# A change to a kernel

A Trainium2 kernel in raw Bass. Each change is traced through the code before it is run; then its result is given, and at the end why.

## The inputs

The reference program's inputs, by name, type and shape:

~~~text
x: float32 [16, 256, 256]
cond_512: float32 [16, 128]
L0_cond_k_aff_w: float32 [256, 128]
L0_cond_k_aff_b: float32 [256]
L0_cond_k_w: float32 [256, 256]
L0_cond_k_b: float32 [256]
L0_cond_o_aff_w: float32 [256, 128]
L0_cond_o_aff_b: float32 [256]
L0_cond_o_w: float32 [256, 256]
L0_cond_o_b: float32 [256]
L1_cond_weight: float32 [256, 256]
L1_cond_bias: float32 [256]
L1_cond_affine_w: float32 [256, 128]
L1_cond_affine_b: float32 [256]
L2_cond_down_project: float32 [256, 64]
L2_cond_down_gamma: float32 [128, 64]
L2_cond_down_beta: float32 [128, 64]
L2_cond_up_project: float32 [64, 256]
L2_cond_up_gamma: float32 [128, 256]
L2_cond_up_beta: float32 [128, 256]
L3_cond_W_dec: float32 [128, 7710]
L3_cond_b_dec: float32 [7710]
L3_cond_V: float32 [30, 256]
~~~

## The kernel

This version passes the check below. Parts that the changes do not touch are left out, as marked.

~~~python
from collections import namedtuple
from contextlib import ExitStack
import concourse.bass as bass
from concourse import mybir
ALU = mybir.AluOpType
ACT = mybir.ActivationFunctionType
AX_X = mybir.AxisListType.X
F32 = mybir.dt.float32
BF16 = mybir.dt.bfloat16
P = 128
LAYERS = 3
NEG = -1e30
EPS = 1e-8
# ... lines 14 to 16 left out
Step = namedtuple("Step", "i par uses")
def following(s):
    return Step(s.i + 1, 1 - s.par, s.uses + s.par)
# ... lines 20 to 27 left out
def cond_resid_kernel(nc, x, cond, ka_w, ka_b, k_w, k_b, oa_w, oa_b, o_w, o_b, w1, b1, la_w, la_b,
                      down, dgamma, dbeta, up, ugamma, ubeta, w_dec, b_dec, v_mat, out):
    B, N, F = x.shape
    S = cond.shape[1]
    H = 16
    D = F // H
    KC = F // P
    RANK = v_mat.shape[0]
    HID = down.shape[1]
    NB = 2
    T = NB * N
    STEPS = B // NB
    Q = T // P
# ... lines 41 to 43 left out
    GC = G // CH
    GAIN = 1.0 / float(S) ** 0.5
    PLACED = len(LEFT_PARTS) + len(RIGHT_PARTS)
    NDEC = w_dec.shape[1]
    UCH = 16
    assert (B, N, F, S, D, KC, XT * H) == (16, 256, 256, P, 16, 2, P) and NDEC == (F + 1) * RANK
    x_rows = x.rearrange("b n f -> (b n) f")
    out_rows = out.rearrange("b n f -> (b n) f")
    rows_dram = nc.dram_tensor("rows_dram", (B, 2 * HID + 2 * F), F32, kind="Internal").ap()
    u_dram = nc.dram_tensor("u_dram", (B, UCH * 512), F32, kind="Internal").ap()
    keys_dram = nc.dram_tensor("keys_dram", (2, 4, H, 2, D, G), F32, kind="Internal").ap()
    with ExitStack() as ctx:
        def sb(name, shape, dt=F32):
            return ctx.enter_context(nc.sbuf_tensor(name, shape, dt))
        def sem(name):
            return ctx.enter_context(nc.semaphore(name))
        ident = sb("ident", [P, P])
        cond_t = sb("cond_t", [P, 32])
        table_a = sb("table_a", [P, STEPS, 8])
        table_c = sb("table_c", [P, STEPS, 17])
        cur_a = sb("cur_a", [P, 8])
        cur_c = sb("cur_c", [P, 2, 17])
        w_t = sb("w_t", [P, LAYERS, KC, F])
        down_sb = sb("down_sb", [P, KC, HID])
        up_pad = sb("up_pad", [P, NB, F])
        v_pad = sb("v_pad", [P, NB, F])
        u_all = sb("u_all", [P, B, KC, RANK])
        biases = sb("biases", [P, 9, KC])
        eps_t = sb("eps_t", [P, 96])
        b_dec_t = sb("b_dec_t", [P, KC, RANK])
        ybias = sb("ybias", [P, STEPS])
        b_dec_c = sb("b_dec_c", [P, 1])
        mask = sb("mask", [P, 2, T], BF16)
        style = sb("style", [P, 6, B])
        style2 = sb("style2", [P, 6, B])
        x_in = sb("x_in", [P, 2, Q, F])
# ... lines 80 to 88 left out
        diag = sb("diag", [P, 2, GC, P])
# ... lines 90 to 101 left out
        w_mod = [sb(f"w_mod{n}", [P, NB, KC, F]) for n in range(LAYERS)]
# ... lines 103 to 109 left out
        raw_w = raw[:, 0:1536].rearrange("p (l k f) -> p l k f", l=LAYERS, k=KC)
        w_sq = raw[:, 1536:3072].rearrange("p (l k f) -> p l k f", l=LAYERS, k=KC)
        raw_a = raw[:, 3072:3840].rearrange("p (l k s) -> p l k s", l=LAYERS, k=KC)
        raw_c = raw[:, 3840:3968]
        aff_t = z[:, :, :, :].rearrange("p a g c -> p (a g c)")[:, 0:768].rearrange("p (l f) -> p l f", l=LAYERS)
        gb = x3[:, :, :].rearrange("p k t -> p (k t)")
        gamma_beta = gb[:, 0:640]
        row_sb = z_t[:, :, :, :].rearrange("p a g c -> p (a g c)")[:, 0:640]
        o_w_perm = y[:, :, :].rearrange("p k t -> p (k t)")[:, 0:512].rearrange("p (o c i) -> p o c i", o=KC, c=KC)
        w_dec_sb = gram[:, 1].rearrange("p a h t -> p (a h t)").bitcast(F32)[:, 0:NDEC]
        u_sb = o_rows[:, :, :, :].rearrange("p h x g -> p (h x g)").rearrange("p (k n) -> p k n", n=512)
        psum = ctx.enter_context(nc.psum_tensor("psum", [P, 8, 512], F32))
# ... lines 122 to 129 stand in the diff
        st_u = sem("st_u")
        ld_u = sem("ld_u")
# ... lines 132 to 138 left out
        ident_1 = sem("ident_1")
        pads_done = sem("pads_done")
        mask_base = sem("mask_base")
        mask_done = sem("mask_done")
        ld_mask = [sem(f"ld_mask{p}") for p in range(2)]
# ... lines 144 to 149 stand in the diff
        su_rows = sem("su_rows")
        su_rows_ev = sem("su_rows_ev")
        su_st = sem("su_st")
        su_dem = sem("su_dem")
        su_var = sem("su_var")
        su_sqrt = sem("su_sqrt")
        su_tab = sem("su_tab")
        su_u = sem("su_u")
        su_u_ev = sem("su_u_ev")
        su_o0 = sem("su_o0")
        su_uadd = sem("su_uadd")
        cur_a_set = sem("cur_a_set")
        wk_done = sem("wk_done")
# ... lines 163 to 199 left out
        y3_done = sem("y3_done")
        c6_mm = sem("c6_mm")
# ... lines 202 to 208 stand in the diff
            body(Step(0, 0, 0), "XSB")
            body(Step(1, 1, 0), "XKSBC")
            with eng.Fori(0, (STEPS - 4) // 2) as m:
                body(Step(2 * m + 2, 0, m + 1), "XKSBC")
                body(Step(2 * m + 3, 1, m + 1), "XKSBC")
            body(Step(STEPS - 2, 0, STEPS // 2 - 1), "KSBC")
            body(Step(STEPS - 1, 1, STEPS // 2 - 1), "BC")
            body(Step(STEPS, 0, STEPS // 2), "C")
        @block.sync
# ... lines 218 to 255 stand in the diff
                        sp.dma_start(dst, u_sb[32 * c:32 * c + B, :, :]).then_inc(st_u, 16)
                    else:
# ... lines 258 to 263 stand in the diff
                        src = u_dram[:, c * P * RANK:(c + 1) * P * RANK].rearrange("b (p k) -> p b k", k=RANK)
                        sp.dma_start(u_all[:, :, c, :], src).then_inc(ld_u, 16)
                    for b in range(NB):
                        src = u_dram.rearrange("(s b) n -> b n s", b=NB)[b][F * RANK:(F + 1) * RANK, :]
                        sp.dma_start(ybias[64 * b:64 * b + RANK, :], src).then_inc(ld_u, 16)
            def gates(s):
                used, first = held(sp, 2 * s.i, NB * s.i)
                rows = rows_dram[bass.ds(first, NB), :]
                wait(sp, gate_mul, used)
                sp.dma_start(down_row[:, :, :, :].rearrange("p b a h -> p b (a h)"),
                             rows[:, 0:2 * HID].unsqueeze(0).to_broadcast([P, NB, 2 * HID])).then_inc(ld_gate, 16)
                gamma, beta = rows[:, 2 * HID:2 * HID + F], rows[:, 2 * HID + F:2 * HID + 2 * F]
                sp.dma_start(up_row[:, :], gamma.unsqueeze(1).to_broadcast([NB, HID, F])).then_inc(ld_gate, 16)
                for b in range(NB):
                    sp.dma_start(beta_pad[HID * b:HID * (b + 1), b, :], beta[b:b + 1, :].to_broadcast([HID, F]))\
                        .then_inc(ld_gate, 16)
            def mask_rows(par):
                for side in range(2):
                    sp.dma_start(gram[96:98, par, side],
                                 mask[96:98, side, :].unsqueeze(1).to_broadcast([2, H, T]))\
                        .then_inc(ld_mask[par], 16)
# ... lines 285 to 294 stand in the diff
                    mask_rows(1)
                for c, done in (("h", h_done), ("m", m_done), ("l", l_done)):
                    sp.wait_ge(done, split)
                    for side, order in enumerate((LEFT_PARTS, RIGHT_PARTS)):
                        for g, o in enumerate(order):
# ... lines 300 to 305 stand in the diff
                    .then_inc(ld_keys[a.par], 16)
            def load_x(a):
                first, used = held(sp, a.i * T, 2 * (a.i - 1))
                rows = x_rows[bass.ds(first, T), :].rearrange("(q p) f -> p q f", p=P)
                wait(sp, xt_mm, used)
                sp.dma_start(x_in[:, a.par], rows).then_inc(ld_x[a.par], 16)
            def body(s, stages):
# ... lines 313 to 316 left out
                if "B" in stages:
                    sp.wait_ge(o_ev, CH * (s.i + 1))
                    for t in range(CH):
                        sp.dma_start(o_t[:, :, t].rearrange("p k x g -> p k (x g)"),
                                     o_rows[32 * t:32 * t + D].rearrange("p h x g -> p h (x g)")).then_inc(ld_o, 16)
                    gates(s)
                if "C" in stages:
                    c = preceding(s)
                    first, ready = held(sp, c.i * T, 2 * (c.i + 1))
# ... lines 326 to 337 stand in the diff
        @block.gpsimd
        def _(pool):
            pool.memset(ident[:, :], 0.0).then_inc(ident_0, 1)
            pool.wait_ge(ident_0, 1)
            pool.affine_select(out=ident[:, :], in_=ident[:, :], compare_op=ALU.not_equal, fill=1.0,
                               base=0, pattern=[[-1, P]], channel_multiplier=1).then_inc(ident_1, 1)
            pool.memset(cond_t[:, :], 0.0).then_inc(pads_done, 1)
            pool.memset(v_pad[:, :, :], 0.0).then_inc(pads_done, 1)
            pool.memset(b_dec_c[:, :], 0.0).then_inc(pads_done, 1)
            pool.memset(ybias[:, :], 0.0).then_inc(pads_done, 1)
            pool.memset(u_pad[:, :, :, :], 0.0).then_inc(pads_done, 1)
            pool.memset(beta_pad[:, :, :], 0.0).then_inc(pads_done, 1)
            pool.memset(up_pad[:, :, :], 0.0).then_inc(pads_done, 1)
            left, right = (mask[96:98, side, :].rearrange("p (t g) -> p t g", t=2) for side in range(2))
            pool.wait_ge(pads_done, 7)
            pool.memset(left, 1.0).then_inc(mask_base, 1)
            pool.memset(right, 0.0).then_inc(mask_base, 1)
            pool.wait_ge(mask_base, 2)
# ... lines 356 to 364 stand in the diff
                b = n % 2
                pool.tensor_tensor(z[:, b], z[:, b], row_inv[:, b, :].unsqueeze(2).to_broadcast([P, GC, 32]),
                                   ALU.mult).then_inc(norm_done, 1)
            def residue(a):
                pool.wait_ge(h_done, a.i + 1)
                wait(pool, l_done, a.i)
                pool.tensor_tensor(rest[:, :, :], keys[:, :, :], part["h"][:, :, :], ALU.subtract)\
                    .then_inc(r1_done, 1)
            def modulate(n, c, col, done):
                styles = cur_c[:, c.par, col:col + 4].rearrange("p (k b) -> p b k", b=NB)
                pool.tensor_tensor(w_mod[n][:, :, :, :], w_t[:, n].unsqueeze(1).to_broadcast([P, NB, KC, F]),
                                   styles.unsqueeze(3).to_broadcast([P, NB, KC, F]), ALU.mult).then_inc(done, 1)
            def modulate_low_rank(c):
# ... lines 378 to 386 left out
                for b in range(NB):
                    beta = down_row[:, b, 1, :].unsqueeze(1).to_broadcast([P, KC, HID])
                    mul = pool.tensor_tensor(w_down[:, b], w_down[:, b], beta, ALU.add)
                mul.then_inc(gate_mul, 1)
                pool.tensor_tensor(w_up_pad[:, :, :], w_up_pad[:, :, :], beta_pad[:, :, :], ALU.add)\
                    .then_inc(gate_mul, 1)
            def body(s, stages):
                c = preceding(s)
# ... lines 395 to 403 stand in the diff
                                       b_dec_t[:, :, :].rearrange("p c k -> p (c k)").unsqueeze(1)
                                       .to_broadcast([P, B, KC * RANK]).rearrange("p b (c k) -> p b c k", c=KC),
                                       ALU.add).then_inc(su_uadd, 1)
                if "C" in stages:
                    modulate_low_rank(c)
# ... lines 409 to 438 stand in the diff
                wait(act, res_done, 2 * a.i)
# ... lines 440 to 446 stand in the diff
                    act.wait_ge(r1_done, a.i)
                    act.wait_ge(h_done, a.i)
                act.wait_ge(cur_a_set, a.i + 1)
                for c in range(KC):
                    act.wait_ge(k_mm, 2 * a.i + c + 1)
                    for b in range(NB):
                        t = slice(N * b, N * (b + 1))
                        act.activation(keys[:, c, t], pa[:, c, t], ACT.Identity, bias=biases[:, 3, c:c + 1],
                                       scale=cur_a[:, 4 + 2 * c + b:5 + 2 * c + b]).then_inc(keys_ev, 1)
            def exponent(s, n):
                act.wait_ge(z_done, CH * s.i + n + 1)
                b = n % 2
                act.activation(z[:, b], z[:, b], ACT.Exp, scale=D ** -0.5).then_inc(exp_done, 1)
            def spread_diagonal(s, n):
                act.wait_ge(zt_done, CH * s.i + n + 1)
                wait(act, av_mm, CH * s.i + n - 1)
                if isinstance(s.i, int) and s.i == 0 and n == 0:
                    act.wait_ge(diag_zero, 1)
                b = n % 2
                for q in range(4):
                    r = slice(32 * q, 32 * q + 32)
                    act.activation(diag[r, b, :, r], z_t[r, b], ACT.Copy).then_inc(diag_done, 1)
            def body(s, stages):
# ... lines 470 to 481 stand in the diff
                    for o in range(KC):
                        act.wait_ge(c2_mm, 2 * c.i + o + 1)
                        for b in range(NB):
                            t = slice(N * b, N * (b + 1))
                            k = 12 + 2 * o + b
                            act.activation(y[:, o, t], pc[:, o, t], ACT.Identity, bias=biases[:, 5, o:o + 1],
# ... lines 488 to 501 left out
                if "X" in stages:
                    x_evacuate(following(following(s)))
                if "C" in stages:
                    wait(act, st_out, 16 * c.i)
                    for o in range(2):
                        act.wait_ge(c7_mm, 2 * c.i + o + 1)
                        act.activation(out_sb[:, 2 * o:2 * o + 2, :].rearrange("p q f -> p (q f)"), pc[:, o, :],
# ... lines 509 to 557 stand in the diff
                dve.wait_ge(cur_a_set, a.i + 1)
                wait(dve, k_mm, 2 * a.i)
                for b in range(NB):
                    for c in range(KC):
                        dve.tensor_scalar(w_mod[0][:, b, c, :], w_t[:, 0, c, :],
                                          cur_a[:, 2 * c + b:2 * c + b + 1], None, ALU.mult).then_inc(wk_done, 1)
# ... lines 564 to 568 left out
            def split_high(a):
                dve.wait_ge(keys_ev, 4 * (a.i + 1))
                if not (isinstance(a.i, int) and a.i == 0):
                    before = preceding(a)
                    dve.wait_ge(ld_gram[before.par], 16 * PLACED * (before.uses + 1))
                dve.tensor_copy(part["h"][:, :, :], keys[:, :, :]).then_inc(h_done, 1)
            def split_low(a):
                dve.wait_ge(r1_done, a.i + 1)
                dve.tensor_copy(part["m"][:, :, :], rest[:, :, :]).then_inc(m_done, 1)
                dve.wait_ge(m_done, a.i + 1)
                dve.tensor_tensor(part["l"][:, :, :], rest[:, :, :], part["m"][:, :, :], ALU.subtract)\
                    .then_inc(l_done, 1)
# ... lines 581 to 590 left out
            def row_sums(s, n):
                k = CH * s.i + n
                b = n % 2
                dve.wait_ge(exp_done, k + 1)
                dve.tensor_reduce(row_sum[:, b, :], z[:, b], AX_X, ALU.add).then_inc(sum_done, 1)
                dve.wait_ge(sum_done, k + 1)
                wait(dve, norm_done, k - 1)
                dve.reciprocal(row_inv[:, b, :], row_sum[:, b, :]).then_inc(inv_done, 1)
            def transpose(s, n):
                k = CH * s.i + n
                b = n % 2
                dve.wait_ge(norm_done, k + 1)
                wait(dve, diag_done, 4 * (k - 1))
                dve.transpose(z_t[:, b].rearrange("p g j -> p (g j)"), z[:, b].rearrange("p g j -> p (g j)"))\
                    .then_inc(zt_done, 1)
            def o_evacuate(s, n):
# ... lines 607 to 612 left out
                src = psum[:, OB + n % 2, :].rearrange("p (r q h) -> p r q h", r=4, q=4)
                dst = o_rows[:, :, :, n * 4:n * 4 + 4].rearrange("p h (t q) r -> p r q (h t)", t=2)
                dve.tensor_copy(dst, src).then_inc(o_ev, 1)
            def add_l0(c, o):
                dve.wait_ge(c1_mm, 2 * c.i + o + 1)
                for b in range(NB):
                    t = slice(N * b, N * (b + 1))
                    k = 4 + 2 * o + b
                    last = dve.scalar_tensor_tensor(x1[:, o, t], pc[:, o, t], cur_c[:, c.par, k:k + 1],
                                                    x_res[:, c.par, o, t], ALU.mult, ALU.add)
                last.then_inc(x1_done, 1)
            def clip(c, o):
                dve.wait_ge(c2_ev, 4 * c.i + 2 * o + 2)
                dve.tensor_scalar(y[:, o, :], y[:, o, :], -CLAMP, CLAMP, ALU.max, ALU.min).then_inc(clip_done, 1)
# ... lines 627 to 644 stand in the diff
                    row_sums(s, 3)
                if "K" in stages:
# ... lines 647 to 655 stand in the diff
                    clip(c, 1)
                    for o in range(KC):
                        dve.wait_ge(clip_done, 2 * c.i + o + 1)
                        dve.tensor_tensor(x2[:, o, :], y[:, o, :], x1[:, o, :], ALU.add).then_inc(x2_done, 1)
# ... lines 660 to 668 stand in the diff
                    dve.tensor_copy(cur_c[:, s.par], table_c[:, s.i, :]).then_inc(cur_c_set, 1)
                    o_evacuate(s, 2)
                if "C" in stages:
                    wait(dve, c7_mm, 2 * c.i)
                    for o in range(KC):
                        dve.wait_ge(c4_mm, 2 * c.i + o + 1)
                        dve.scalar_tensor_tensor(x3[:, o, :], x2[:, o, :], 2.0, pc[:, o, :], ALU.mult, ALU.add)\
# ... lines 676 to 685 left out
                if "C" in stages:
                    for o in range(KC):
                        dve.wait_ge(c6_mm, 2 * c.i + o + 1)
                        dve.tensor_tensor(x3[:, o, :], pc[:, o, :], x3[:, o, :], ALU.add).then_inc(x4_done, 1)
                if "S" in stages:
# ... lines 691 to 710 stand in the diff
            keep_x(following(first))
            split_high(following(first))
            split_low(following(first))
            steps(dve, body)
# ... lines 715 to 755 stand in the diff
                for c in range(KC):
                    for q in range(Q):
                        last = nc.tensor.transpose(pa[:, c, q * P:(q + 1) * P],
                                                   x_in[:, a.par, q, c * P:(c + 1) * P], ident[:, :])
                    last.then_inc(xt_mm, 1)
            def project_keys(a):
                pe.wait_ge(xt_ev, a.i + 1)
                pe.wait_ge(wk_done, 4 * (a.i + 1))
                for o in range(KC):
                    for b in range(NB):
                        for c in range(KC):
# ... lines 767 to 786 stand in the diff
                    grp = (g // 4) * GC + n * 4 + g % 4
                    for q in range(4):
                        last = mm(psum[32 * q:32 * q + 32, SC + n % 2, 32 * g:32 * g + 32],
                                  left[:, :, q * G + grp], right[:, :, q * G + grp],
                                  start=True, stop=True)
                last.then_inc(g_mm, 1)
            def values(s, n):
                if n == 0:
                    pe.wait_ge(ld_keys[s.par], 16 * (s.uses + 1))
                    if isinstance(s.i, int) and s.i == 0:
                        pe.wait_ge(su_o0, 1)
# ... lines 798 to 800 left out
                for r in range(4):
                    for c in range(4):
                        last = mm(psum[32 * c:32 * c + D, OB + n % 2, P * r:P * (r + 1)],
# ... lines 804 to 817 left out
            def layer1(c):
                pe.wait_ge(x1_done, 2 * (c.i + 1))
                pe.wait_ge(w1_done, c.i + 1)
                for o in range(KC):
                    for b in range(NB):
                        for k in range(KC):
                            last = mm(pc[:, o, N * b:N * (b + 1)], w_mod[2][:, b, k, o * P:(o + 1) * P],
                                      x1[:, k, N * b:N * (b + 1)], start=(k == 0), stop=(k == KC - 1))
                    last.then_inc(c2_mm, 1)
            def low_rank_in(w, src, done):
                for k in range(KC):
                    for b in range(NB):
                        last = mm(pc[64 * b:64 * b + 64, 0, 0:N], w[:, b, k, :], src[:, k, N * b:N * (b + 1)],
                                  start=(k == 0), stop=(k == KC - 1))
                last.then_inc(done, 1)
            def low_rank_out(w, src, done):
                for o in range(KC):
                    for b in range(NB):
                        last = mm(pc[:, o, N * b:N * (b + 1)], w[:, b, o * P:(o + 1) * P], src[:, :],
                                  start=True, stop=True)
                    last.then_inc(done, 1)
# ... lines 839 to 851 stand in the diff
                    values(s, 0)
                    values(s, 1)
# ... lines 854 to 877 left out
                if rest:
                    pe.wait_ge(x4_done, 2 * (c.i + 1))
                    for o in range(2):
                        for q in range(2 * o, 2 * o + 2):
                            for k in range(KC):
                                at = (q % 2) * F + k * P
                                last = nc.tensor.transpose(pc[:, o, at:at + P], x3[:, k, q * P:(q + 1) * P],
                                                           ident[:, :])
                        last.then_inc(c7_mm, 1)
# ... lines 887 to 897 stand in the diff
_INS = ['x', 'cond_512', 'L0_cond_k_aff_w', 'L0_cond_k_aff_b', 'L0_cond_k_w', 'L0_cond_k_b', 'L0_cond_o_aff_w',
        'L0_cond_o_aff_b', 'L0_cond_o_w', 'L0_cond_o_b', 'L1_cond_weight', 'L1_cond_bias', 'L1_cond_affine_w',
# ... lines 900 to 913 left out
    for i, (shape, dtype) in enumerate(_OUTS):
# ... lines 915 to 920 left out
~~~

## The check

Each version is built for the chip and then run in the instruction-level simulator with its race detector on. The run must end, and the outputs must be finite and agree with the reference within bounds. A version can fail by a data race, a semaphore race, a deadlock, NaN or inf, wrong values, a read of memory that it has not written, or a refusal by the build. The simulator fills memory that was never written with NaN and refuses most reads of bytes that still belong to an earlier tile. The race detector takes semaphore waits and drains, with what follows from them, as order. Queue order serves between TensorE's matmuls and transposes, except in the row-tile case below; on another engine it does not order a compute instruction's write after an earlier compute instruction's read, whatever the distance. It also counts as data races, when nothing orders them, two engines on one PSUM bank and 32-partition quadrant, reads included; two matmuls from different row tiles of one tiling mode into one bank and quadrant; and two Pool instructions in which different Q7 cores both read or both write the same 16 partitions, the cores being counted from each operand's start partition. A wait on an engine's compute instruction covers its earlier compute instructions. Most reads of SBUF or PSUM bytes last written under another tensor's name are refused, padding included.

## Change 1, to the kernel above

~~~diff
--- before.py
+++ after.py
@@ -122,8 +122,12 @@
         SC, OB, PA, PC = 0, 2, 4, 6
         pa = psum[:, PA:PA + 2, :]
         pc = psum[:, PC:PC + 2, :]
+        ld_k = sem("ld_k")
         ld_w = sem("ld_w")
-        ld_dec = sem("ld_dec")
+        ld_g = sem("ld_g")
+        ld_wdec = sem("ld_wdec")
+        ld_pads = sem("ld_pads")
+        ld_bias_k = sem("ld_bias_k")
         ld_bias = sem("ld_bias")
         ld_x = [sem(f"ld_x{p}") for p in range(2)]
         st_rows = sem("st_rows")
@@ -144,6 +148,7 @@
         diag_zero = sem("diag_zero")
         su_perm = sem("su_perm")
         su_t = sem("su_t")
+        su_aff = sem("su_aff")
         su_ev = sem("su_ev")
         su_sq = sem("su_sq")
         su_style = sem("su_style")
@@ -202,7 +207,13 @@
         x4_done = sem("x4_done")
         c7_mm = sem("c7_mm")
         out_ev = sem("out_ev")
+        W_BANK = (2, 3, 6)
+        DEM = (slice(0, 2 * B), slice(2 * B, 6 * B))
         block = ctx.enter_context(nc.Block())
+        def bias_column(v, c, permuted):
+            if permuted:
+                return v.rearrange("(a c d) -> c d a", a=H // 2, c=KC)[c]
+            return v.rearrange("(c p) -> c p", c=KC)[c]
         def perm(ap):
             return ap.rearrange("p (a c d) -> p c d a", a=H // 2, c=KC)
         def steps(eng, body):
@@ -218,38 +229,25 @@
         def _(sp):
             def load(dst, src, s):
                 sp.dma_start(dst, src).then_inc(s, 16)
+            load(raw_c[0:B, :], cond, ld_k)
+            load(raw_a[:, 0], ka_w.rearrange("(k p) s -> p k s", p=P), ld_k)
+            for c in range(KC):
+                load(raw_w[:, 0, c], k_w.rearrange("(a c d) i -> c d a i", a=H // 2, c=KC)[c], ld_k)
+            load(x_in[:, 0], x_rows[0:T, :].rearrange("(q p) f -> p q f", p=P), ld_x[0])
             with nc.allow_non_contiguous_dma(reason="bias columns"):
-                load(raw_c[0:B, :], cond, ld_w)
-                for n, w in enumerate((ka_w, oa_w, la_w)):
-                    load(raw_a[:, n], w.rearrange("(k p) s -> p k s", p=P), ld_w)
-                for c in range(KC):
-                    load(raw_w[:, 0, c], k_w.rearrange("(a c d) i -> c d a i", a=H // 2, c=KC)[c], ld_w)
-                for n, w in ((1, o_w), (2, w1)):
-                    load(raw_w[:, n], w.rearrange("(k p) i -> p k i", p=P), ld_w)
-                load(x_in[:, 0], x_rows[0:T, :].rearrange("(q p) f -> p q f", p=P), ld_x[0])
-                for n, (v, permuted) in enumerate(((ka_b, False), (oa_b, True), (la_b, False),
-                                                   (k_b, True), (o_b, False), (b1, False))):
+                for n, v, permuted in ((0, ka_b, False), (3, k_b, True)):
                     for c in range(KC):
-                        if permuted:
-                            src = v.rearrange("(a c d) -> c d a", a=H // 2, c=KC)[c]
-                        else:
-                            src = v.rearrange("(c p) -> c p", c=KC)[c]
-                        load(biases[:, n, c:c + 1], src, ld_bias)
-                load(down_sb[:, :, :], down.rearrange("(k p) h -> p k h", p=P), ld_w)
-                for n, (w, o) in enumerate(((dgamma, 0), (dbeta, HID), (ugamma, 2 * HID), (ubeta, 2 * HID + F))):
-                    load(gamma_beta[:, o:o + w.shape[1]], w, ld_w)
-                load(w_dec_sb, w_dec, ld_dec)
-                for c in range(KC):
-                    load(b_dec_t[:, c, :], b_dec[c * P * RANK:(c + 1) * P * RANK].rearrange("(p k) -> p k", k=RANK), ld_dec)
-                sp.wait_ge(pads_done, 7)
-                for b in range(NB):
-                    load(up_pad[HID * b:HID * (b + 1), b, :], up, ld_dec)
-                    load(v_pad[64 * b:64 * b + RANK, b, :], v_mat, ld_dec)
-                    load(b_dec_c[64 * b:64 * b + RANK, :], b_dec[F * RANK:(F + 1) * RANK].rearrange("(k o) -> k o", o=1), ld_dec)
-                sp.wait_ge(su_rows_ev, 2)
-                sp.dma_start(rows_dram, row_sb[0:B, :]).then_inc(st_rows, 16)
+                        load(biases[:, n, c:c + 1], bias_column(v, c, permuted), ld_bias_k)
+            for n, w in ((1, oa_w), (2, la_w)):
+                load(raw_a[:, n], w.rearrange("(k p) s -> p k s", p=P), ld_w)
+            for n, w in ((1, o_w), (2, w1)):
+                load(raw_w[:, n], w.rearrange("(k p) i -> p k i", p=P), ld_w)
+            load(w_dec_sb, w_dec, ld_wdec)
+            for w, o in ((dgamma, 0), (dbeta, HID), (ugamma, 2 * HID), (ubeta, 2 * HID + F)):
+                load(gamma_beta[:, o:o + w.shape[1]], w, ld_g)
+            load(down_sb[:, :, :], down.rearrange("(k p) h -> p k h", p=P), ld_g)
             def decoder_out():
-                sp.wait_ge(su_u_ev, 3)
+                sp.wait_ge(su_u_ev, 4)
                 for c in range(4):
                     dst = u_dram.rearrange("b (k c n) -> c b k n", c=4, n=512)[c]
                     if c < 3:
@@ -258,6 +256,7 @@
                         sp.dma_start(dst[:, 0:3, :], u_sb[96:96 + B, 0:3, :]).then_inc(st_u, 16)
                         last = NDEC - (UCH - 1) * 512
                         sp.dma_start(dst[:, 3, 0:last], u_sb[96:96 + B, 3, 0:last]).then_inc(st_u, 16)
+            def decoder_in():
                 sp.wait_ge(st_u, 16 * 5)
                 with nc.allow_non_contiguous_dma(reason="bias columns"):
                     for c in range(KC):
@@ -285,10 +284,12 @@
             def spread(a):
                 evacuated, read, split, stored = held(sp, 4 * (a.i + 1), CH * (a.i - 1), a.i + 1, 64 * (a.uses + 1))
                 sp.wait_ge(keys_ev, evacuated)
-                for q in range(4):
+                def store_keys(q):
                     sp.dma_start(keys_dram[a.par, q].rearrange("j t d g -> d (j t) g"),
                                  keys[:, :, :].rearrange("p b (t q g) -> p (b t) q g", t=2, q=4)[:, :, q, :])\
                         .then_inc(st_keys[a.par], 16)
+                store_keys(0)
+                store_keys(1)
                 wait(sp, g_mm, read)
                 if isinstance(a.i, int) and a.i == 1:
                     sp.wait_ge(su_u, UCH)
@@ -300,6 +301,9 @@
                             if o == c:
                                 sp.dma_start(gram[16 * g:16 * g + 16, a.par, side, :, :], part[c][:, :, :])\
                                     .then_inc(ld_gram[a.par], 16)
+                    if c == "m":
+                        store_keys(2)
+                        store_keys(3)
                 sp.wait_ge(st_keys[a.par], stored)
                 wait(sp, av_mm, read)
                 sp.dma_start(keys_v[:, a.par, :, :], keys_dram[a.par].rearrange("q j t d g -> (q j t) d g"))\
@@ -326,12 +330,15 @@
                     rows = out_rows[bass.ds(first, T), :].rearrange("(q p) f -> p q f", p=P)
                     sp.wait_ge(out_ev, ready)
                     sp.dma_start(rows, out_sb[:, :, :]).then_inc(st_out, 16)
+            load_x(Step(1, 1, 0))
             sp.wait_ge(mask_done, 2)
             mask_rows(0)
-            load_x(Step(1, 1, 0))
             spread(Step(0, 0, 0))
+            sp.wait_ge(su_rows_ev, 2)
+            sp.dma_start(rows_dram, row_sb[0:B, :]).then_inc(st_rows, 16)
             decoder_out()
             spread(Step(1, 1, 0))
+            decoder_in()
             sp.wait_ge(st_rows, 16)
             steps(sp, body)
             sp.wait_ge(st_out, 16 * STEPS)
@@ -356,9 +363,20 @@
             for ap, fill in ((left, 0.0), (right, NEG)):
                 pool.affine_select(out=ap, in_=ap, compare_op=ALU.is_equal, fill=fill, base=0,
                                    pattern=[[-1, 2], [0, N]], channel_multiplier=1).then_inc(mask_done, 1)
-            pool.wait_ge(mask_done, 2)
-            pool.wait_ge(su_dem, 1)
-            pool.memset(diag[:, :, :, :], 0.0).then_inc(diag_zero, 1)
+            with nc.allow_non_contiguous_dma(reason="bias columns"):
+                for n, v, permuted in ((4, o_b, False), (1, oa_b, True), (2, la_b, False), (5, b1, False)):
+                    for c in range(KC):
+                        pool.dma_start(biases[:, n, c:c + 1], bias_column(v, c, permuted)).then_inc(ld_bias, 16)
+                pool.wait_ge(pads_done, 7)
+                for b in range(NB):
+                    pool.dma_start(up_pad[HID * b:HID * (b + 1), b, :], up).then_inc(ld_pads, 16)
+                    pool.dma_start(v_pad[64 * b:64 * b + RANK, b, :], v_mat).then_inc(ld_pads, 16)
+                    pool.dma_start(b_dec_c[64 * b:64 * b + RANK, :],
+                                   b_dec[F * RANK:(F + 1) * RANK].rearrange("(k o) -> k o", o=1))\
+                        .then_inc(ld_pads, 16)
+                for c in range(KC):
+                    pool.dma_start(b_dec_t[:, c, :], b_dec[c * P * RANK:(c + 1) * P * RANK]
+                                   .rearrange("(p k) -> p k", k=RANK)).then_inc(ld_pads, 16)
             def normalise(s, n):
                 pool.wait_ge(inv_done, CH * s.i + n + 1)
                 pool.wait_ge(exp_done, CH * s.i + n + 1)
@@ -395,9 +413,11 @@
                 if "B" in stages:
                     normalise(s, 0)
                     normalise(s, 1)
+                if "K" in stages:
+                    residue(following(s))
                 if isinstance(s.i, int) and s.i == 0:
                     pool.wait_ge(ld_u, 64)
-                    pool.wait_ge(ld_dec, 16 * 9)
+                    pool.wait_ge(ld_pads, 16 * 8)
                     pool.tensor_tensor(table_c[:, :, 16], ybias[:, :], b_dec_c[:, :].to_broadcast([P, STEPS]),
                                        ALU.add).then_inc(su_uadd, 1)
                     pool.tensor_tensor(u_all[:, :, :, :], u_all[:, :, :, :],
@@ -409,30 +429,29 @@
                 if "B" in stages:
                     normalise(s, 2)
                     normalise(s, 3)
-                if "K" in stages:
-                    residue(following(s))
                 if "B" in stages:
                     pool.wait_ge(cur_c_set, s.i + 1)
                     wait(pool, c1_mm, 2 * s.i)
                     modulate(1, s, 0, wo_done)
                     wait(pool, c2_mm, 2 * s.i)
                     modulate(2, s, 8, w1_done)
+            pool.wait_ge(mask_done, 2)
             residue(Step(0, 0, 0))
+            pool.wait_ge(su_dem, 2)
+            pool.memset(diag[:, :, :, :], 0.0).then_inc(diag_zero, 1)
             residue(Step(1, 1, 0))
             steps(pool, body)
         @block.scalar
         def _(act):
-            for n in range(LAYERS):
-                act.wait_ge(su_t, 3 + n)
-                act.activation(w_t[:, n].rearrange("p k f -> p (k f)"), psum[:, 2 + n, :], ACT.Copy)\
-                    .then_inc(su_ev, 1)
-                act.activation(w_sq[:, n].rearrange("p k f -> p (k f)"), psum[:, 2 + n, :], ACT.Square)\
-                    .then_inc(su_sq, 1)
-            act.wait_ge(su_rows, 1)
-            act.activation(row_sb[0:32, 0:2 * HID], psum[0:32, 7, 0:2 * HID], ACT.Copy).then_inc(su_rows_ev, 1)
-            act.activation(row_sb[0:32, 2 * HID:640], psum[0:32, 6, :], ACT.Copy).then_inc(su_rows_ev, 1)
-            act.wait_ge(su_var, 1)
-            act.activation(eps_t[:, :], eps_t[:, :], ACT.Sqrt).then_inc(su_sqrt, 1)
+            def weights(n):
+                act.wait_ge(su_t, (2, 4, 5)[n])
+                src = psum[:, W_BANK[n], :]
+                act.activation(w_t[:, n].rearrange("p k f -> p (k f)"), src, ACT.Copy).then_inc(su_ev, 1)
+                act.activation(w_sq[:, n].rearrange("p k f -> p (k f)"), src, ACT.Square).then_inc(su_sq, 1)
+            def square_roots(n):
+                act.wait_ge(su_var, n + 1)
+                t = DEM[n]
+                act.activation(eps_t[:, t], eps_t[:, t], ACT.Sqrt).then_inc(su_sqrt, 1)
             def x_evacuate(a):
                 act.wait_ge(xt_mm, 2 * (a.i + 1))
                 wait(act, k_mm, 2 * a.i)
@@ -440,7 +459,7 @@
                 act.activation(x_t[:, :, :], pa, ACT.Copy).then_inc(xt_ev, 1)
             def keys_evacuate(a):
                 if isinstance(a.i, int) and a.i == 0:
-                    act.wait_ge(ld_bias, 16 * 12)
+                    act.wait_ge(ld_bias_k, 16 * 4)
                 else:
                     before = preceding(a)
                     act.wait_ge(st_keys[before.par], 64 * (before.uses + 1))
@@ -470,12 +489,13 @@
                 c = preceding(s)
                 if "B" in stages:
                     exponent(s, 1)
+                if "K" in stages:
+                    keys_evacuate(following(s))
+                if "B" in stages:
                     spread_diagonal(s, 0)
                     spread_diagonal(s, 1)
                     exponent(s, 2)
                     exponent(s, 3)
-                if "K" in stages:
-                    keys_evacuate(following(s))
                 if "C" in stages:
                     act.wait_ge(cur_c_set, c.i + 1)
                     wait(act, x2_done, 2 * c.i)
@@ -509,49 +529,43 @@
                                        ACT.Copy).then_inc(out_ev, 1)
                 if "S" in stages:
                     exponent(following(s), 0)
+            weights(0)
             x_evacuate(Step(0, 0, 0))
+            square_roots(0)
             keys_evacuate(Step(0, 0, 0))
             x_evacuate(Step(1, 1, 0))
+            weights(1)
+            weights(2)
+            act.wait_ge(su_rows, 1)
+            act.activation(row_sb[0:32, 0:2 * HID], psum[0:32, 7, 192:192 + 2 * HID], ACT.Copy).then_inc(su_rows_ev, 1)
+            act.activation(row_sb[0:32, 2 * HID:640], psum[0:32, 1, :], ACT.Copy).then_inc(su_rows_ev, 1)
+            square_roots(1)
             keys_evacuate(Step(1, 1, 0))
             exponent(Step(0, 0, 0), 0)
             steps(act, body)
         @block.vector
         def _(dve):
-            dve.wait_ge(ld_w, 16 * 13)
-            for o in range(KC):
-                dve.tensor_copy(o_w_perm[:, o].rearrange("p c (d a) -> p c d a", d=D), perm(raw_w[:, 1, o, :]))\
-                    .then_inc(su_perm, 1)
-            dve.wait_ge(su_t, 2)
-            dve.wait_ge(pads_done, 7)
-            flat = psum[:, 0:2, :].rearrange("p k n -> p (k n)")
-            dve.tensor_copy(aff_t[:, 0, :], flat[:, 0:F]).then_inc(su_ev, 1)
-            dve.tensor_copy(aff_t[:, 1, :].rearrange("p (c d a) -> p c d a", c=KC, d=D), perm(flat[:, F:2 * F]))\
-                .then_inc(su_ev, 1)
-            dve.tensor_scalar(aff_t[:, 2, :], flat[:, 2 * F:3 * F], GAIN, None, ALU.mult).then_inc(su_ev, 1)
-            dve.tensor_copy(cond_t[:, 0:B], flat[:, 3 * F:3 * F + B]).then_inc(su_ev, 1)
-            dve.wait_ge(su_style, 1)
-            dve.wait_ge(ld_bias, 16 * 12)
-            dve.tensor_tensor(style[:, :, :], psum[:, 5, 0:96].rearrange("p (k b) -> p k b", b=B),
-                              biases[:, 0:3, :].rearrange("p l c -> p (l c)").unsqueeze(2).to_broadcast([P, 6, B]),
-                              ALU.add).then_inc(su_st, 1)
-            dve.wait_ge(su_st, 1)
-            dve.tensor_tensor(style2[:, :, :], style[:, :, :], style[:, :, :], ALU.mult).then_inc(su_st, 1)
             def by_step(ap):
                 return ap.rearrange("p c (s b) -> p c s b", b=NB)
             def columns(table, at):
                 return table[:, :, at:at + 4].rearrange("p s (c b) -> p c s b", b=NB)
-            dve.tensor_copy(columns(table_a, 0), by_step(style[:, 0:2, :])).then_inc(su_tab, 1)
-            dve.tensor_copy(columns(table_c, 0), by_step(style[:, 2:4, :])).then_inc(su_tab, 1)
-            dve.tensor_copy(columns(table_c, 8), by_step(style[:, 4:6, :])).then_inc(su_tab, 1)
-            dve.wait_ge(su_dem, 1)
-            dve.tensor_scalar(eps_t[:, :], psum[:, 0, 0:96], EPS, None, ALU.add).then_inc(su_var, 1)
-            dve.wait_ge(su_sqrt, 1)
-            dem = style2[:, :, :].rearrange("p k b -> p (k b)")
-            dve.reciprocal(dem, eps_t[:, :]).then_inc(su_st, 1)
-            dve.wait_ge(su_st, 3)
-            dve.tensor_copy(columns(table_a, 4), by_step(style2[:, 0:2, :])).then_inc(su_tab, 1)
-            dve.tensor_copy(columns(table_c, 4), by_step(style2[:, 2:4, :])).then_inc(su_tab, 1)
-            dve.tensor_copy(columns(table_c, 12), by_step(style2[:, 4:6, :])).then_inc(su_tab, 1)
+            def styles(n, layers):
+                k = slice(2 * layers.start, 2 * layers.stop)
+                dve.wait_ge(su_style, n + 1)
+                cols = psum[:, 7, k.start * B:k.stop * B].rearrange("p (k b) -> p k b", b=B)
+                dve.tensor_tensor(style[:, k, :], cols, biases[:, layers, :].rearrange("p l c -> p (l c)")
+                                  .unsqueeze(2).to_broadcast([P, k.stop - k.start, B]), ALU.add).then_inc(su_st, 1)
+                dve.wait_ge(su_st, 3 * n + 1)
+                dve.tensor_tensor(style2[:, k, :], style[:, k, :], style[:, k, :], ALU.mult).then_inc(su_st, 1)
+            def demodulations(n):
+                t = DEM[n]
+                dve.wait_ge(su_dem, n + 1)
+                dve.tensor_scalar(eps_t[:, t], psum[:, 7, 96 + t.start:96 + t.stop], EPS, None, ALU.add)\
+                    .then_inc(su_var, 1)
+                dve.wait_ge(su_sqrt, n + 1)
+                dem = style2[:, :, :].rearrange("p k b -> p (k b)")
+                dve.reciprocal(dem[:, t], eps_t[:, t]).then_inc(su_st, 1)
+                dve.wait_ge(su_st, 3 * n + 3)
             def prepare_a(a):
                 wait(dve, keys_ev, 4 * a.i)
                 dve.tensor_copy(cur_a[:, :], table_a[:, a.i, :]).then_inc(cur_a_set, 1)
@@ -627,18 +641,23 @@
             def body(s, stages):
                 c = preceding(s)
                 a = following(s)
+                if "B" in stages:
+                    transpose(s, 0)
+                    row_sums(s, 1)
+                if "K" in stages:
+                    split_high(a)
                 if "C" in stages:
                     dve.wait_ge(cur_c_set, c.i + 1)
                     dve.wait_ge(res_done, 2 * (c.i + 1))
                     wait(dve, x2_done, 2 * c.i)
                     add_l0(c, 0)
                 if "B" in stages:
-                    transpose(s, 0)
-                    row_sums(s, 1)
+                    transpose(s, 1)
                 if "C" in stages:
                     add_l0(c, 1)
-                if "B" in stages:
-                    transpose(s, 1)
+                if "K" in stages:
+                    split_low(a)
+                if "B" in stages:
                     shift(s, 2)
                     shift(s, 3)
                     row_sums(s, 2)
@@ -647,9 +666,6 @@
                     keep_x(a)
                 if "B" in stages:
                     transpose(s, 2)
-                if "K" in stages:
-                    split_high(a)
-                if "B" in stages:
                     transpose(s, 3)
                 if "C" in stages:
                     clip(c, 0)
@@ -660,9 +676,6 @@
                 if "B" in stages:
                     o_evacuate(s, 0)
                     o_evacuate(s, 1)
-                if "K" in stages:
-                    split_low(a)
-                if "B" in stages:
                     if isinstance(s.i, int) and s.i == 0:
                         dve.wait_ge(su_uadd, 1)
                     wait(dve, y3_done, s.i - 1)
@@ -691,20 +704,54 @@
                     shift(a, 0)
                     row_sums(a, 0)
                     shift(a, 1)
-            dve.wait_ge(su_tab, 6)
+            dve.wait_ge(su_t, 1)
+            dve.wait_ge(pads_done, 7)
+            dve.tensor_copy(aff_t[:, 0, :], psum[:, 0, 0:F]).then_inc(su_aff, 1)
+            dve.tensor_copy(cond_t[:, 0:B], psum[:, 1, F:F + B]).then_inc(su_aff, 1)
+            dve.wait_ge(ld_bias_k, 16 * 4)
+            styles(0, slice(0, 1))
+            dve.tensor_copy(columns(table_a, 0), by_step(style[:, 0:2, :])).then_inc(su_tab, 1)
+            dve.wait_ge(su_ev, 1)
+            dve.wait_ge(su_tab, 1)
+            for b in range(NB):
+                for c in range(KC):
+                    dve.tensor_scalar(w_mod[0][:, b, c, :], w_t[:, 0, c, :],
+                                      table_a[:, 0, 2 * c + b:2 * c + b + 1], None, ALU.mult).then_inc(wk_done, 1)
+            demodulations(0)
+            dve.tensor_copy(columns(table_a, 4), by_step(style2[:, 0:2, :])).then_inc(su_tab, 1)
+            dve.wait_ge(su_tab, 2)
+            dve.tensor_copy(cur_a[:, :], table_a[:, 0, :]).then_inc(cur_a_set, 1)
+            dve.wait_ge(ld_w, 16 * 4)
+            for o in range(KC):
+                dve.tensor_copy(o_w_perm[:, o].rearrange("p c (d a) -> p c d a", d=D), perm(raw_w[:, 1, o, :]))\
+                    .then_inc(su_perm, 1)
             first = Step(0, 0, 0)
-            prepare_a(first)
+            dve.wait_ge(ld_bias, 16 * 8)
             keep_x(first)
             split_high(first)
+            dve.wait_ge(su_t, 3)
+            dve.tensor_copy(aff_t[:, 1, :].rearrange("p (c d a) -> p c d a", c=KC, d=D), perm(psum[:, 0, F:2 * F]))\
+                .then_inc(su_aff, 1)
+            dve.tensor_scalar(aff_t[:, 2, :], psum[:, 1, 0:F], GAIN, None, ALU.mult).then_inc(su_aff, 1)
             split_low(first)
             prepare_a(following(first))
+            styles(1, slice(1, 3))
+            dve.tensor_copy(columns(table_c, 0), by_step(style[:, 2:4, :])).then_inc(su_tab, 1)
+            dve.tensor_copy(columns(table_c, 8), by_step(style[:, 4:6, :])).then_inc(su_tab, 1)
+            demodulations(1)
+            dve.tensor_copy(columns(table_c, 4), by_step(style2[:, 2:4, :])).then_inc(su_tab, 1)
+            dve.tensor_copy(columns(table_c, 12), by_step(style2[:, 4:6, :])).then_inc(su_tab, 1)
+            dve.wait_ge(su_ev, 2)
+            dve.wait_ge(su_sq, 2)
+            dve.memset(psum[:, OB:OB + 2, :], 0.0).then_inc(su_o0, 1)
+            dve.wait_ge(su_u, UCH // 2)
+            dve.tensor_copy(u_sb[:, 0:2, :], psum[:, 6:8, :]).then_inc(su_u_ev, 1)
             dve.wait_ge(su_u, UCH)
-            dve.tensor_copy(u_sb[:, 0:3, :], psum[:, 0:3, :]).then_inc(su_u_ev, 1)
-            dve.tensor_copy(u_sb[0:96, 3, :], psum[0:96, 3, :]).then_inc(su_u_ev, 1)
+            dve.tensor_copy(u_sb[:, 2, :], psum[:, 6, :]).then_inc(su_u_ev, 1)
+            dve.tensor_copy(u_sb[0:96, 3, :], psum[0:96, 7, :]).then_inc(su_u_ev, 1)
             last = NDEC - (UCH - 1) * 512
-            dve.tensor_copy(u_sb[96:128, 3, 0:last], psum[96:128, 3, 0:last]).then_inc(su_u_ev, 1)
-            dve.wait_ge(su_u_ev, 3)
-            dve.memset(psum[:, OB:OB + 2, :], 0.0).then_inc(su_o0, 1)
+            dve.tensor_copy(u_sb[96:128, 3, 0:last], psum[96:128, 7, 0:last]).then_inc(su_u_ev, 1)
+            dve.wait_ge(st_rows, 16)
             shift(first, 0)
             row_sums(first, 0)
             shift(first, 1)
@@ -715,41 +762,35 @@
         @block.tensor
         def _(pe):
             mm = nc.tensor.matmul
-            pe.wait_ge(ident_1, 1)
-            pe.wait_ge(ld_w, 16 * 13)
-            slot = psum[:, 0:5, :].rearrange("p k (s n) -> p (k s) n", n=P)
-            for n in range(LAYERS):
+            def affine_transposes(n):
                 for c in range(KC):
-                    last = nc.tensor.transpose(slot[:, 2 * n + c, :], raw_a[:, n, c, :], ident[:, :])
-                    if 2 * n + c == 3:
-                        last.then_inc(su_t, 1)
-            nc.tensor.transpose(slot[:, 6, 0:B], raw_c[0:B, :], ident[0:B, 0:B]).then_inc(su_t, 1)
-            pe.wait_ge(su_perm, 2)
-            for n in range(LAYERS):
+                    k = 2 * n + c
+                    last = nc.tensor.transpose(psum[:, k // 4, (k % 4) * P:(k % 4 + 1) * P], raw_a[:, n, c, :],
+                                               ident[:, :])
+                return last
+            def weight_transposes(n):
                 for c in range(KC):
                     for o in range(KC):
                         src = raw_w[:, n, o, :]
                         src = o_w_perm[:, o, c, :] if n == 1 else src[:, c * P:(c + 1) * P]
-                        last = nc.tensor.transpose(slot[:, 8 + 4 * n + 2 * c + o, :], src, ident[:, :])
+                        k = 2 * c + o
+                        last = nc.tensor.transpose(psum[:, W_BANK[n], k * P:(k + 1) * P], src, ident[:, :])
                 last.then_inc(su_t, 1)
-            pe.wait_ge(su_ev, 7)
-            for n in range(LAYERS):
-                for c in range(KC):
-                    src = aff_t[:, n, c * P:(c + 1) * P]
-                    k = (2 * n + c) * B
-                    last = mm(psum[:, 5, k:k + B], src, cond_t[:, 0:B], start=True, stop=True)
-            last.then_inc(su_style, 1)
-            mm(psum[0:32, 7, 0:2 * HID], cond_t[:, :], gamma_beta[:, 0:2 * HID], start=True, stop=True)
-            mm(psum[0:32, 6, :], cond_t[:, :], gamma_beta[:, 2 * HID:640], start=True, stop=True).then_inc(su_rows, 1)
-            pe.wait_ge(su_st, 2)
-            pe.wait_ge(su_sq, LAYERS)
-            for n in range(LAYERS):
-                for o in range(KC):
-                    k = (2 * n + o) * B
+            def style_products(layers):
+                for n in layers:
                     for c in range(KC):
-                        last = mm(psum[:, 0, k:k + B], w_sq[:, n, c, o * P:(o + 1) * P], style2[:, 2 * n + c, :],
-                                  start=(c == 0), stop=(c == KC - 1))
-            last.then_inc(su_dem, 1)
+                        k = (2 * n + c) * B
+                        last = mm(psum[:, 7, k:k + B], aff_t[:, n, c * P:(c + 1) * P], cond_t[:, 0:B],
+                                  start=True, stop=True)
+                last.then_inc(su_style, 1)
+            def square_sums(layers):
+                for n in layers:
+                    for o in range(KC):
+                        k = 96 + (2 * n + o) * B
+                        for c in range(KC):
+                            last = mm(psum[:, 7, k:k + B], w_sq[:, n, c, o * P:(o + 1) * P], style2[:, 2 * n + c, :],
+                                      start=(c == 0), stop=(c == KC - 1))
+                last.then_inc(su_dem, 1)
             def x_transposes(a):
                 pe.wait_ge(ld_x[a.par], 16 * (a.uses + 1))
                 wait(pe, keys_ev, 4 * a.i)
@@ -767,20 +808,17 @@
                             last = mm(pa[:, o, N * b:N * (b + 1)], w_mod[0][:, b, c, o * P:(o + 1) * P],
                                       x_t[:, c, N * b:N * (b + 1)], start=(c == 0), stop=(c == KC - 1))
                     last.then_inc(k_mm, 1)
-            def decoder():
-                pe.wait_ge(ld_dec, 16 * 9)
-                pe.wait_ge(su_var, 1)
-                for k in range(UCH):
+            def decoder(half):
+                for k in range(UCH // 2 * half, UCH // 2 * (half + 1)):
                     q = k % 4
                     w = min(512, NDEC - 512 * k)
-                    mm(psum[32 * q:32 * q + 32, k // 4, 0:w], cond_t[:, :], w_dec_sb[:, 512 * k:512 * k + w],
+                    mm(psum[32 * q:32 * q + 32, 6 + k // 4 % 2, 0:w], cond_t[:, :], w_dec_sb[:, 512 * k:512 * k + w],
                        start=True, stop=True).then_inc(su_u, 1)
             def scores(s, n):
                 if n == 0:
                     pe.wait_ge(ld_gram[s.par], 16 * PLACED * (s.uses + 1))
                 if isinstance(s.i, int) and s.i == 0 and n == 0:
                     pe.wait_ge(ld_mask[0], 32)
-                    pe.wait_ge(su_u_ev, 3)
                 wait(pe, z_done, CH * s.i + n - 1)
                 left, right = (gram[0:98, s.par, side].rearrange("p h (t m) -> p (h t) m", t=2) for side in range(2))
                 for g in range(GC):
@@ -839,13 +877,13 @@
             def body(s, stages):
                 c, a = preceding(s), following(s)
                 attention, rest = "B" in stages, "C" in stages
+                if "K" in stages:
+                    project_keys(a)
                 if rest:
                     project_o(c)
                 if attention:
                     scores(s, 2)
                     scores(s, 3)
-                if "K" in stages:
-                    project_keys(a)
                 if rest:
                     layer1(c)
                 if attention:
@@ -887,11 +925,40 @@
                 if "S" in stages:
                     scores(a, 1)
             first = Step(0, 0, 0)
+            pe.wait_ge(ident_1, 1)
+            pe.wait_ge(ld_k, 16 * 4)
+            affine_transposes(0)
+            nc.tensor.transpose(psum[:, 1, F:F + B], raw_c[0:B, :], ident[0:B, 0:B]).then_inc(su_t, 1)
+            weight_transposes(0)
             x_transposes(first)
+            pe.wait_ge(su_aff, 2)
+            style_products((0,))
+            pe.wait_ge(su_st, 2)
+            pe.wait_ge(su_sq, 1)
+            square_sums((0,))
             project_keys(first)
             x_transposes(following(first))
-            decoder()
+            pe.wait_ge(ld_w, 16 * 4)
+            affine_transposes(1)
+            affine_transposes(2).then_inc(su_t, 1)
+            pe.wait_ge(su_perm, 2)
+            weight_transposes(1)
+            weight_transposes(2)
+            pe.wait_ge(su_aff, 4)
+            style_products((1, 2))
+            pe.wait_ge(ld_g, 16 * 5)
+            mm(psum[0:32, 7, 192:192 + 2 * HID], cond_t[:, :], gamma_beta[:, 0:2 * HID], start=True, stop=True)
+            mm(psum[0:32, 1, :], cond_t[:, :], gamma_beta[:, 2 * HID:640], start=True, stop=True).then_inc(su_rows, 1)
+            pe.wait_ge(su_st, 5)
+            pe.wait_ge(su_sq, LAYERS)
+            square_sums((1, 2))
+            pe.wait_ge(ld_wdec, 16)
+            pe.wait_ge(su_rows_ev, 2)
+            pe.wait_ge(su_var, 2)
+            decoder(0)
             project_keys(following(first))
+            pe.wait_ge(su_u_ev, 1)
+            decoder(1)
             scores(first, 0)
             scores(first, 1)
             steps(pe, body)
~~~

### Trace

1. Hunks in order.
- Semaphores: `ld_dec` splits into `ld_wdec` and `ld_pads`; `ld_k`, `ld_g`, `ld_bias_k`, `su_aff` are new.
- `W_BANK = (2, 3, 6)`, `DEM = (0:32, 32:96)`, `bias_column`.
- SP loads regrouped; pad loads and eight bias columns leave SP; `rows_dram` store moves.
- `decoder_out` waits `su_u_ev` 4; `decoder_in` is split off.
- `store_keys` 0, 1 early; 2, 3 after part "m".
- SP prologue reordered.
- Pool issues bias and pad DMAs; `diag` memset moves behind `su_dem` 2; `residue` moves earlier.
- ACT: `weights`, `square_roots`; `keys_evacuate` earlier in body; row copies from banks 7 and 1.
- DVE: `styles`, `demodulations` on bank 7; body reordered; prologue interleaved; `u_sb` from banks 6, 7.
- PE: set-up split by layer; `decoder(half)` into banks 6, 7; the `su_u_ev` wait leaves `scores`; `project_keys` first in body.

2. Load counts. `ld_k`: cond, ka_w, two k_w halves = 4, waited 64. `ld_w`: 2 + 2 = 4, waited 64. `ld_g`: 4 + 1 = 5, waited 80. `ld_bias_k`: 4, waited 64. `ld_bias`: 8, waited 128. `ld_pads`: 3·2 + 2 = 8, waited 128. `ld_wdec`: 16. Every wait is for the full total. `gamma_beta` is 640 wide = 2·HID + 2·256, so HID = 64.

3. Set-up counters. `su_t`: 1 cond transpose, 2 weights 0, 3 affine 2, 4 weights 1, 5 weights 2; ACT waits 2, 4, 5 and DVE 1, 3, which match. `su_st`: 1 add, 2 square, 3 reciprocal, then 4, 5, 6; DVE waits 1, 3, 4, 6, PE waits 2 and 5. `su_ev` and `su_sq` now come from ACT alone, 1 per layer. `su_u_ev` reaches 1 + 3 = 4. `su_style`, `su_dem`, `su_var`, `su_sqrt` each reach 2. All consistent.

4. Banks 0 and 1. PE writes bank 0 columns 0:256 and bank 1 columns 256:272; DVE reads after `su_t` 1. `affine_transposes(1)` writes bank 0 columns 256:512 and `(2)` bank 1 columns 0:256, after PE's `su_aff` 2 wait. DVE reads them after `su_t` 3, raising `su_aff` to 4. `mm(psum[0:32, 1, :] ...)` follows `pe.wait_ge(su_aff, 4)`. ACT reads it after `su_rows`; `scores(first, ...)` follows `pe.wait_ge(su_rows_ev, 2)`. The removed `su_u_ev` wait in `scores` guarded banks 0 to 2, which the decoder no longer uses. Closed.

5. Banks 2, 3, 6. ACT `weights(0)` reads bank 2, `weights(1)` bank 3; the DVE memset of `OB:OB + 2` waits `su_ev` 2 and `su_sq` 2. Bank 6 is read by `weights(2)`; `decoder(0)` follows `pe.wait_ge(su_sq, LAYERS)`. These three are ordered.

6. Bank 7, first layer. `style_products((0,))` writes 0:32; DVE reads after `su_style` 1. `square_sums((0,))` writes 96:128 after `su_st` 2, which covers that read. DVE reads 96:128 after `su_dem` 1 (raises `su_var` 1). `style_products((1, 2))` follows `su_aff` 4, a later DVE instruction, so the read is covered.

7. Bank 7, second layer. PE issues, in order: `style_products((1, 2))` ending in `then_inc(su_style, 1)` (value 2), then `pe.wait_ge(ld_g, 16 * 5)`, then `mm(psum[0:32, 7, 192:192 + 2 * HID], ...)`, columns 192:320 on quadrant 0. DVE `styles(1, slice(1, 3))` has `k = slice(2, 6)`, waits `su_style` 2 and reads `psum[:, 7, 32:96]` on all 128 partitions, raising `su_st` to 4. Does anything order this read against the matmul? The PE waits before the matmul are `su_aff` 4 and `ld_g`. `su_aff` 4 comes from the `aff_t[:, 2, :]` instruction, which stands before `styles(1)` on DVE; `ld_g` comes from DMAs. The PE wait on `su_st` 5 stands after both row matmuls. In the other direction, DVE's waits before the read are `su_style` 2, raised before the matmul, and those in `split_low(first)` and `prepare_a`: `r1_done` 1, `m_done` 1, `keys_ev` 4, `cur_a_set` 2, `k_mm` 2. All trace back to `project_keys(first)`, earlier on PE; none reaches `su_rows`. The Trainium skill, "PSUM — Partial Sum Buffer", states that two engines on one bank and quadrant collide even at disjoint columns. A TensorE write and a VectorE read on bank 7, quadrant 0, are unordered: a data race.

8. Bank 7 again, with ACT. `act.wait_ge(su_rows, 1)` is followed by a read of `psum[0:32, 7, 192:320]`. PE `square_sums((1, 2))` writes bank 7 columns 128:192 after `su_st` 5 and `su_sq` 3. `su_sq` 3 comes from `weights(2)`, before the row copy on ACT, and `pe.wait_ge(su_rows_ev, 2)` stands only after `square_sums`. ACT does not wait on `su_dem`. This is a second unordered pair. The same ACT read is also unordered against the DVE reads in `styles(1)` and `demodulations(1)`: ACT waits on `su_var` 2 only afterwards, and DVE has no wait on `su_rows_ev` before them. Reads against reads count. In the old code these used banks 5, 7, 0 separately.

9. Can a deadlock come before step 7? DVE `wk_done` 4 needs `su_ev` 1 (ACT `weights(0)`, `su_t` 2) and `su_tab` 1. PE `square_sums((0,))` needs `su_st` 2, `su_sq` 1; `demodulations(0)` needs ACT `square_roots(0)`, which follows `x_evacuate(0)` (`xt_mm` 2, already issued). `project_keys(first)` needs `xt_ev` 1 and `wk_done` 4. `keys_evacuate(0)` needs `cur_a_set` 1 and `k_mm`. `x_transposes(1)` needs `ld_x[1]` and `keys_ev` 4. Beyond DVE's earlier waits, `su_perm` 2 needs only `ld_w`. `su_aff` 4 needs `keep_x`, `split_high(first)` (`keys_ev` 4) and `su_t` 3. The body of `keep_x` is left out. On the printed lines PE reaches the row matmul without a cycle.

10. Decoder. Half 0, k = 0..7, gives banks 6, 6, 6, 6, 7, 7, 7, 7, after `su_rows_ev` 2 and `su_var` 2. DVE copies both banks to `u_sb[:, 0:2]` after `su_u` 8; half 1 waits `su_u_ev` 1. k = 15 writes `last` columns on quadrant 3 of bank 7, as copied. The `su_u` increments come from TensorE matmuls in program order. Closed.

11. Aliases. `row_sb` lies in `z_t`; DVE waits `st_rows` 16 before its first `transpose`. `aff_t` lies in `z`; its last PE read precedes `scores`, which `shift(first, 0)` consumes in lines left out. The definition of `raw` is left out, so the `diag` memset is judged only on `su_dem` 2, which follows every PE read of `raw`.

12. Build. The `raw_w[:, 0, c]` load leaves `allow_non_contiguous_dma`, but its last dim `i` is contiguous, 256 elements. Pool DMAs touch only SBUF and DRAM. No SBUF tensor is added; five semaphores net. The total count cannot be formed from the printed lines.

13. Body reorder. `keys_evacuate` waits `st_keys` at 64·(uses + 1), still four stores per `spread`. The `su_tab` 6 wait is gone; `table_c` copies reach later readers through `su_u_ev`, `st_u`, `ld_u` and later DVE waits such as `sum_done`. Several deciding body lines are left out; any fault there lies after the prologue.

14. Forecast. The bank 7 conflicts of steps 7 and 8 have no ordering wait on any schedule and lie in the prologue, ahead of any possible fault in the reordered bodies. The first should be the row matmul into `psum[0:32, 7, 192:320]` against the DVE read in `styles(1)`, or the ACT row copy against `square_sums((1, 2))`. The version is expected to fail by a data race.

Verdict before the run: it fails with a data race (chance of passing: 3 in 100).

### Result

The version failed with a data race.

~~~text
PsumBankConflict: PSUM bank conflict (core 0): DVE READ(psum) and the earlier PE WRITE(psum) both use PSUM bank 7, partitions 0-31, and nothing orders them: the earlier instruction is PE instruction #54 and engine DVE is only synchronized with PE instructions through #53.
Prior Instruction I-2062 :  PE Matmult wait:S[ld_g]>=80 out=[dt.float32@psum_set+3776:[[4096, 32], [1, 128]]] in=[dt.float32@x3_set:[[1024, 128], [1, 128]], dt.float32@cond_t_set:[[32, 128], [1, 32]]] start_tensor_calc=True stop_tensor_calc=True tile_size=(128, 32) tile_position=(0, 0) 
Current Instruction I-1213 : DVE TensorTensor wait:S[su_style]>=2 out=[dt.float32@style_set+32:[[96, 128], [1, 64]]] in=[dt.float32@psum_set+3616:[[4096, 128], [1, 64]], dt.float32@biases_set+2:[[18, 128], [1, 4], [0, 16]]] op=AluOpType.add  update:S[su_st]++1
~~~

## Trying a fix

Step 7 found this pair: PE instruction #54, the row product that waits `ld_g` 80, writes bank 7 partitions 0-31, while the DVE add waits only `su_style` 2, hence synchronisation through #53. Bank 0 is free after `su_aff` 4, and moving product and copy there also closes step 8.

~~~diff
--- before.py
+++ after.py
@@ -538,5 +538,5 @@
             weights(2)
             act.wait_ge(su_rows, 1)
-            act.activation(row_sb[0:32, 0:2 * HID], psum[0:32, 7, 192:192 + 2 * HID], ACT.Copy).then_inc(su_rows_ev, 1)
+            act.activation(row_sb[0:32, 0:2 * HID], psum[0:32, 0, 0:2 * HID], ACT.Copy).then_inc(su_rows_ev, 1)
             act.activation(row_sb[0:32, 2 * HID:640], psum[0:32, 1, :], ACT.Copy).then_inc(su_rows_ev, 1)
             square_roots(1)
@@ -948,5 +948,5 @@
             style_products((1, 2))
             pe.wait_ge(ld_g, 16 * 5)
-            mm(psum[0:32, 7, 192:192 + 2 * HID], cond_t[:, :], gamma_beta[:, 0:2 * HID], start=True, stop=True)
+            mm(psum[0:32, 0, 0:2 * HID], cond_t[:, :], gamma_beta[:, 0:2 * HID], start=True, stop=True)
             mm(psum[0:32, 1, :], cond_t[:, :], gamma_beta[:, 2 * HID:640], start=True, stop=True).then_inc(su_rows, 1)
             pe.wait_ge(su_st, 5)
~~~

The DVE reads of bank 0 end before `su_aff` 4, the ACT copy follows `su_rows`, and `scores(first, 0)` follows `su_rows_ev` 2. Bank 7 then passes only between PE and DVE, through `su_style`, `su_st`, `su_dem` and `su_var`. No count or allocation changes. The remaining risk is a fault in the reordered bodies, where several deciding lines are left out and which the first failure could have hidden. Chance of passing: 80 in 100.

The patched version passed the check.

The pass confirms that bank 0 is a safe place for the row product and its copy in the simulator; the patched version was not run on a chip. This is a cure: no wait is added, and the printed lines show no overlap or part of the change given up. The forecast's "Bank 7 then passes only between PE and DVE, through `su_style`, `su_st`, `su_dem` and `su_var`" is too narrow: the decoder's use of it goes through `su_u` and `su_u_ev`, and in the bodies ScalarE reads bank 7 through `pc`.

## Why change 1 failed

The rule comes from the Trainium skill, "PSUM — Partial Sum Buffer": two different engines that access one bank and 32-partition quadrant at the same time collide, even at disjoint columns. By that page an overlap on a chip raises `PSUM_COLLISION` and can corrupt the read; not run. Before the change, the set-up kept this row product alone in bank 7, with the style products in bank 5 and the square sums in bank 0.

The trace in hindsight. Step 7 decided it. Step 12's "five semaphores net" holds: six are added (`ld_k`, `ld_g`, `ld_wdec`, `ld_pads`, `ld_bias_k`, `su_aff`) and `ld_dec` goes. One slip: step 4 says that the removed `su_u_ev` wait guarded banks 0 to 2; at 3 it covered the copies of all four old decoder banks, 0 to 3, of which `scores` writes 0 and 1. The step's conclusion stands, since the decoder no longer uses banks 0 and 1. Step 8's pairs were not reported, since the run stopped first; the repair removes them too. Steps 9, 11 and 13 rested partly on left-out lines (`keep_x`, `shift`, `raw`, the bodies). The patched version keeps those parts and passed, which settles them for the simulator, along with the semaphore total left open in step 12.

To carry over. When a change packs several set-up results into one PSUM bank, list every TensorE write and every ScalarE or VectorE read or write of that bank per quadrant, and find an order, by a wait or a chain of waits, between each pair on different engines, reads against reads included. Disjoint columns do not separate them.
